# Retention attention plus two rounds of routed expert feed-forward

A Trainium2 kernel in raw Bass, and a series of changes to it. Each change is traced through the code, then its result is given.

The kernel runs 16 slots on five engine queues. Slot `i` does the expert feed-forward of one 512-row item and the retention of one 256-row batch, while `prep_transpose`, `prep_logits`, `router` and `prep_combine` get item `i + 1` ready; the eight items pass twice, the second round reading what the first stored. TensorE multiplies into eight PSUM banks, where `up` and `down` serve the experts, `pp` serves preparation and finish, and `m0`, `m1` and `yy` serve retention. ScalarE and VectorE empty the banks, GpSimd does powers and the expert sums, and the sync queue moves data. All order between engines comes from hand-counted semaphores: `at(i, per_slot, nth)` turns an item and a step into the count to wait for.

## The inputs

The reference program's inputs, by name, type and shape:

~~~text
L0_attn_x: float32 [16, 256, 128]
L0_attn_W_q: float32 [128, 128]
L0_attn_W_k: float32 [128, 128]
L0_attn_W_v: float32 [128, 128]
L0_attn_W_o: float32 [128, 128]
L0_attn_gn_weight: float32 [128]
L0_attn_gn_bias: float32 [128]
L0_ffn_norm_w: float32 [128]
L0_ffn_w_macro: float32 [4, 128]
L0_ffn_w_micro: float32 [4, 2, 128]
L0_ffn_w1: float32 [8, 256, 128]
L0_ffn_w2: float32 [8, 128, 256]
~~~

## The kernel

This version passes the check below. Parts that the changes do not touch are left out, as marked.

~~~python
from contextlib import ExitStack
import concourse.bass as bass
from concourse import mybir
F32 = mybir.dt.float32
F32R = mybir.dt.float32r
ALU = mybir.AluOpType
ACT = mybir.ActivationFunctionType
AX_X = mybir.AxisListType.X
P = 128
B, T, D = 16, 256, 128
H = 16
DH = D // H
GH = 4
G = H // GH
TB = T // P
ITEM = 512
TI = ITEM // P
NI = B * T // ITEM
SLOTS = 2 * NI
E = 8
NG, PG = 4, 2
F = 256
FC = F // P
K = E * FC
LAG = 3
RING = 4
NR = NG + E
LN_EPS = 1e-5
RMS_EPS = 1e-6
TOPK_EPS = 1e-9
LNC = NI
LNT = B * T // P // LNC
CONST = {}
# ... lines 34 to 39 left out
NCONST = _at
NFIRST = CONST["qdecay"][0]
WGROUPS = 2 + 2 * K // 4
LN_BEFORE = 3
ROUTER_OPS = 24
V_COPIES = 3
QK_OPS = 3
GN_OPS = 10
def constants():
    import numpy as np
    c = np.zeros((P, NCONST), np.float32)
    def put(name, a):
        lo, hi = CONST[name]
        c[:, lo:hi] = np.asarray(a, np.float64).reshape(a.shape[0], -1)
# ... lines 54 to 56 left out
    t = np.arange(T)[None, :]
    put("ident", np.eye(P))
    put("causal", np.triu(np.ones((P, P))))
    same = (head[:, None] == head[None, :]).astype(float)
# ... lines 61 to 68 left out
    put("earlier", np.tile((np.arange(NG)[:, None] > np.arange(NG)[None, :]).astype(float)[None], (P, 1, 1)))
    put("wins_needed", np.tile(np.arange(NG)[None] - 1.0, (P, 1)))
    put("minus_half", np.full((P, 8), -0.5))
    return c
def at(i, per_slot, nth):
    return i * per_slot + nth
def wait(eng, sem, value):
    if isinstance(value, int) and value <= 0:
        return
    eng.wait_ge(sem, value)
def program(nc, x, w_q, w_k, w_v, w_o, gn_weight, gn_bias, norm_w, w_macro, w_micro, w1, w2, const, out):
    z_dram = nc.dram_tensor("z_rounds", (2 * NI * ITEM, D), F32, kind="Internal").ap()
    xa_dram = nc.dram_tensor("x_plus_attn", (B * T, D), F32, kind="Internal").ap()
    c_dram = nc.dram_tensor("combine", (SLOTS * E * TI, P), F32, kind="Internal").ap()
    x_rows = x.rearrange("b t d -> (b t) d")
    out_rows = out.rearrange("b t d -> (b t) d")
    def item_rows(rows, i):
        return rows[bass.ds(i * ITEM, ITEM), :].rearrange("(t p) d -> p t d", p=P)
    def batch_rows(rows, b):
        return rows[bass.ds(b * T, T), :].rearrange("(t p) d -> p t d", p=P)
    with ExitStack() as ctx:
        def sb(name, shape, dt=F32):
            return ctx.enter_context(nc.sbuf_tensor(name, shape, dt))
        def bank(name):
            return ctx.enter_context(nc.psum_tensor(name, [P, 512], F32))
        def sem(name):
            return ctx.enter_context(nc.semaphore(name))
        cst = sb("cst", [P, NCONST])
        def const_of(name):
            return cst[:, CONST[name][0]:CONST[name][1]]
        ident = const_of("ident")
        vecs = sb("vecs", [P, 3])
        norm_col, gnw_col, gnb_col = (vecs[:, n:n + 1] for n in range(3))
        wnat = sb("wnat", [P, 4, D])
        rnat = sb("rnat", [NR, D])
        wT = sb("wT", [P, 4, D])
        rhi = sb("rhi", [P, P], F32R)
# ... lines 106 to 112 left out
        w2nat_sb = sb("w2nat", [P, E, F])
        w2nat = w2nat_sb[:]
        def w2nat_block(c):
            return w2nat_sb[:, c // FC, (c % FC) * P:(c % FC + 1) * P]
        stats = sb("stats", [P, LNC, LNT, 6])
        ln = sb("ln", [P, LNC, 6, LNT])
        zt = sb("zt", [P, TI, D])
        zn = sb("zn", [P, TI, D])
        ms = sb("ms", [P, 2, TI])
        rstd = sb("rstd", [P, TI])
        zhi = sb("zhi", [P, 2, ITEM], F32R)
        zlo = sb("zlo", [P, 2, ITEM], F32R)
        lgT = sb("lgT", [P, ITEM])
        logit = sb("logit", [P, TI, NR])
        rt = sb("rt", [P, 24, TI * NG])
        beats = sb("beats", [P, 3, TI, NG, NG])
        combine = sb("combine_tok", [P, NG, PG, TI])
        combine_T = sb("combine_T", [E * TI, P])
        cbc = sb("cbc", [P, 2, E, ITEM])
        hf = sb("hf", [P, RING, ITEM])
        hhi = sb("hhi", [P, RING, ITEM], F32R)
        hlo = sb("hlo", [P, RING, ITEM], F32R)
        prod = sb("prod", [P, 2, ITEM])
        acc = sb("acc", [P, 2, ITEM])
        base = sb("base", [P, TI, D])
        xa_in = sb("xa_in", [P, TI, D])
        res = sb("res", [P, TI, D])
        xt = sb("xt", [P, TB, D])
        xres = sb("xres", [P, TB, D])
# ... lines 142 to 149 left out
        A = sb("A", [P, TB, G, GH, P])
# ... lines 151 to 158 left out
        down = [bank(f"down{n}") for n in range(2)]
        m0, m1, pp, yy = bank("m0"), bank("m1"), bank("pp"), bank("yy")
        wbank = up + down
        s_const0 = sem("s_const0")
# ... lines 163 to 192 left out
        s_lgT = sem("s_lgT")
        s_lgT_sb = sem("s_lgT_sb")
        s_logit = sem("s_logit")
        s_logit_sb = sem("s_logit_sb")
        s_router = sem("s_router")
        s_tanh = sem("s_tanh")
# ... lines 199 to 231 left out
        def slots_of(eng, slot, pairs_alone=0):
            slot(0, 0, first=True)
            with eng.Fori(0, NI // 2) as it:
                slot(it * 2 + 1, 1)
                slot(it * 2 + 2, 0)
            with eng.Fori(NI // 2, NI - 1 - pairs_alone) as it:
                slot(it * 2 + 1, 1, second=True)
                slot(it * 2 + 2, 0, second=True)
            for i in range(SLOTS - 1 - 2 * pairs_alone, SLOTS - 1):
                slot(i, i % 2, second=True)
            slot(SLOTS - 1, 1, second=True, last=True)
        block = ctx.enter_context(nc.Block())
        @block.sync
        def _(sp):
# ... lines 246 to 256 left out
            def store_piece(n):
                sp.wait_ge(s_ln, n + 1)
                sp.dma_start(z_pieces[n], xall[:, n]).then_inc(s_z_stored, 16)
            store_piece(0)
            def load_item(j, stored):
                sp.wait_ge(s_zn, at(j, 1, 0))
                sp.wait_ge(s_z_stored, stored * 16)
                sp.dma_start(zt[:], item_rows(z_dram, j)).then_inc(s_zt, 16)
            def spread(j, par, prods):
                sp.wait_ge(s_cT_sb, at(j, 1, 1))
                rows = c_dram[bass.ds(j * (E * TI), E * TI), :]
                sp.dma_start(rows, combine_T[:]).then_inc(s_c_stored, 16)
                wait(sp, s_prod, prods)
                sp.wait_ge(s_c_stored, at(j, 16, 16))
                flat = rows.rearrange("(o r) p -> o (r p)", o=1).broadcast_to([P, E * ITEM])
                sp.dma_start(cbc[:, par].rearrange("p e t -> p (e t)"), flat).then_inc(s_cbc, 16)
# ... lines 273 to 275 left out
            def finish_loads(i, second):
                sp.dma_start(base[:], item_rows(z_dram, i)).then_inc(s_base, 16)
                if second:
                    sp.wait_ge(s_xa_stored, (i - NI) * 32 + 32)
                    sp.dma_start(xa_in[:], item_rows(xa_dram, i - NI)).then_inc(s_xa_in, 16)
            def finish_store(i, second):
                if second:
                    sp.wait_ge(s_fin_out, at(i - NI, 1, 1))
                else:
                    sp.wait_ge(s_fin_sum, at(i, 1, 1))
                dst = item_rows(out_rows, i - NI) if second else item_rows(z_dram, i + NI)
                sp.dma_start(dst, res[:]).then_inc(s_z_stored, 16)
            def store_retention(b):
                sp.wait_ge(s_wo_sb, at(b, 1, 1))
                sp.dma_start(batch_rows(xa_dram, b), xa_out[:]).then_inc(s_xa_stored, 16)
            def slot(i, par, first=False, second=False, last=False):
                if not first:
                    finish_loads(i - 1, second)
                if not last:
                    sp.wait_ge(s_xT, at(i, 1, 1))
                    if first:
                        sp.wait_ge(s_z_stored, 16)
                    sp.dma_start(xt[:], batch_rows(z_dram, i + 1)).then_inc(s_xt, 16)
                if not first:
                    store_retention(i - 1)
                    sp.dma_start(xres[:], batch_rows(x_rows, i)).then_inc(s_xres, 16)
                if not last and not (isinstance(i, int) and i == SLOTS - 2):
                    load_item(i + 2, LN_BEFORE if first else LNC + i - 1)
                if first:
                    for n in range(LN_BEFORE, LNC):
                        store_piece(n)
                else:
                    finish_store(i - 1, second)
                if not last:
                    spread(i + 1, 1 - par, at(i, E, 0))
            slots_of(sp, slot, pairs_alone=1)
            store_retention(B - 1)
            finish_loads(SLOTS - 1, True)
            finish_store(SLOTS - 1, True)
            sp.wait_ge(s_z_stored, 16 * (LNC + SLOTS))
            sp.wait_ge(s_xa_stored, 16 * B)
            sp.wait_ge(s_c_stored, 16 * SLOTS)
        @block.tensor
        def _(pe):
            pe.wait_ge(s_const0, 16)
            def weights(n):
# ... lines 322 to 325 left out
                if n == 0:
                    pe.wait_ge(s_wnat, 64)
                    for m in range(4):
                        mm = pe.transpose(o[:, m * P:(m + 1) * P], wnat[:, m, :], ident)
                elif n == 1:
                    pe.wait_ge(s_rnat, 32)
                    mm = pe.transpose(o[:, 0:NR], rnat[:, :], ident[0:NR, 0:NR])
                else:
                    pe.wait_ge(s_w1nat if n < 2 + K // 4 else s_w2nat, 16)
                    for m in range(4):
                        c = (n - 2) * 4 + m
                        src = w1nat[:, c, :] if c < K else w2nat_block(c - K)
                        mm = pe.transpose(o[:, m * P:(m + 1) * P], src, ident)
                mm.then_inc(s_wtp, 1)
            def prep_transpose(j, par):
                pe.wait_ge(s_zn, at(j, 1, 1))
                wait(pe, s_cT_sb, at(j, 1, 0))
                for t in range(TI):
                    mm = pe.transpose(pp[:, t * P:(t + 1) * P], zn[:, t, :], ident)
                mm.then_inc(s_zT, 1)
            def prep_logits(j, par):
                pe.wait_ge(s_zlo, at(j, 1, 1))
                pe.matmul(pp[:, :], rhi[:], zhi[:, par, :], start=True, stop=False)
                pe.matmul(pp[:, :], rlo[:], zhi[:, par, :], start=False, stop=False)
                pe.matmul(pp[:, :], rhi[:], zlo[:, par, :], start=False, stop=True).then_inc(s_lgT, 1)
            def prep_logits_back(j):
                pe.wait_ge(s_lgT_sb, at(j, 1, 1))
                for t in range(TI):
                    mm = pe.transpose(pp[:, t * P:(t + 1) * P], lgT[:, t * P:(t + 1) * P], ident)
                mm.then_inc(s_logit, 1)
            def prep_combine(j):
                pe.wait_ge(s_router, at(j, ROUTER_OPS, ROUTER_OPS))
                pe.transpose(pp[0:E * TI, 0:P], combine[:].rearrange("p g k t -> p (g k t)"), ident)\
                    .then_inc(s_cT, 1)
            def expert_up(i, par, k):
                if k == 0:
                    pe.wait_ge(s_zlo, at(i, 1, 1))
                wait(pe, s_hhi, at(i, K, k - 1))
                o = up[k % 2][:, :]
                pe.matmul(o, w1hi[:, k, :], zhi[:, par, :], start=True, stop=False)
                pe.matmul(o, w1lo[:, k, :], zhi[:, par, :], start=False, stop=False)
                pe.matmul(o, w1hi[:, k, :], zlo[:, par, :], start=False, stop=True).then_inc(s_up, 1)
            def expert_down(i, k):
                e, first = k // FC, k % FC == 0
                pe.wait_ge(s_hlo, at(i, K, k + 1))
                if first:
                    wait(pe, s_prod, at(i, E, e - 1))
                o = down[e % 2][:, :]
                pe.matmul(o, w2hi[:, k, :], hhi[:, k % RING, :], start=first, stop=False)
                pe.matmul(o, w2lo[:, k, :], hhi[:, k % RING, :], start=False, stop=False)
                pe.matmul(o, w2hi[:, k, :], hlo[:, k % RING, :], start=False, stop=not first)\
                    .then_inc(s_down, 1)
            def finish(i, par):
                pe.wait_ge(s_acc, at(i, E - 1, E - 1))
                pe.wait_ge(s_logit_sb, min(i + 3, SLOTS) if isinstance(i, int) else at(i, 1, 3))
                for t in range(TI):
                    mm = pe.transpose(pp[:, t * P:(t + 1) * P], acc[:, par, t * P:(t + 1) * P], ident)
                mm.then_inc(s_fin, 1)
            def ret_transpose(i):
                if isinstance(i, int) and i == 0:
                    pe.wait_ge(s_ln, 1)
                else:
                    pe.wait_ge(s_xt, at(i - 1, 16, 16))
                wait(pe, s_A, at(i, TB * G, 0))
                src = xall[:, 0] if isinstance(i, int) and i == 0 else xt
                for t in range(TB):
                    mm = pe.transpose(m0[:, t * P:(t + 1) * P], src[:, t, :], ident)
                mm.then_inc(s_xT, 1)
            def ret_qk(i):
                pe.wait_ge(s_xT_sb, at(i, 1, 1))
                pe.matmul(m1[:, 0:T], wT[:, 0, :], xT[:], start=True, stop=True)
                pe.matmul(m1[:, T:2 * T], wT[:, 1, :], xT[:], start=True, stop=True).then_inc(s_qk, 1)
            def ret_vk(i):
                for t in range(TB):
                    mm = pe.matmul(m0[:, t * T:(t + 1) * T], xT[:, t * P:(t + 1) * P],
                                   wT[:, 1:3, :].rearrange("p a n -> p (a n)"), start=True, stop=True)
                mm.then_inc(s_vk, 1)
            def ret_state(i):
                pe.wait_ge(s_k0, at(i, 1, 1))
                pe.wait_ge(s_v_sb, at(i, V_COPIES, V_COPIES))
                pe.wait_ge(s_qk_sb, at(i, QK_OPS, QK_OPS))
                pe.matmul(m1[:, 0:P], k0[:], v0[:], start=True, stop=True).then_inc(s_state, 1)
            def ret_score(i, t, g):
                o = (m0, m1)[g % 2]
                if t == 0 and g == 1:
                    pe.wait_ge(s_state_sb, at(i, 1, 1))
                n = t * G + g
                if n >= 2:
                    pe.wait_ge(s_A, at(i, TB * G, n - 1))
                rows = slice(32 * g, 32 * g + 32)
                pe.matmul(o[:, :], kT[rows, t * P:(t + 1) * P], qblk[rows, :, t * P:(t + 1) * P],
                          start=True, stop=True, tile_position=(32 * g, 0)).then_inc(s_score, 1)
            def ret_av(i, t):
                pe.wait_ge(s_A, at(i, TB * G, (t + 1) * G))
                o = yy[:, t * P:(t + 1) * P]
                if t == 0:
                    wait(pe, s_wo_sb, at(i, 1, 0))
                else:
                    pe.matmul(o, state[:], q1[:], start=True, stop=False, skip_group_check=True)
                for h in range(GH):
                    for g in range(G):
                        mm = pe.matmul(yy[32 * g:32 * g + 32, t * P:(t + 1) * P],
                                       vpad[:, t, g, h, :, :].rearrange("p a b -> p (a b)"),
                                       A[:, t, g, h, :], start=(t == 0 and h == 0), stop=(h == GH - 1),
                                       tile_position=(0, 32 * g), skip_group_check=True)
                mm.then_inc(s_av, 1)
            def ret_head_mean(i):
                pe.wait_ge(s_gn, at(i, GN_OPS, 6))
                pe.matmul(yy[:, T:T + 2], const_of("headmean"), ghm[:], start=True, stop=True)\
                    .then_inc(s_gn_ps, 1)
            def ret_out(i):
                pe.wait_ge(s_yn, at(i, 1, 1))
                for t in range(TB):
                    mm = pe.matmul(yy[:, T + t * P:T + (t + 1) * P], ynT[:, t * P:(t + 1) * P], wT[:, 3, :],
                                   start=True, stop=True)
                mm.then_inc(s_wo, 1)
            for n in range(4):
                weights(n)
# ... lines 444 to 456 left out
            def slot(i, par, first=False, second=False, last=False):
                for k in range(K):
                    expert_up(i, par, k)
                    if k >= LAG:
                        expert_down(i, k - LAG)
                    elif not first:
                        expert_down(i - 1, k - LAG + K)
                    if k == 0:
                        ret_transpose(i)
                    if k == 1:
                        ret_qk(i)
                    if k == 2:
                        ret_vk(i)
                    if k == 1 and not first:
                        ret_head_mean(i - 1)
                    if k == 4:
                        ret_state(i)
                    if k == 6 and not first:
                        ret_out(i - 1)
                    if not last:
                        if k == 3:
                            prep_transpose(i + 1, 1 - par)
                        if k == 5:
                            prep_logits(i + 1, 1 - par)
                        if k == 6:
                            prep_logits_back(i + 1)
                    if k == 9 and not first:
                        finish(i - 1, 1 - par)
                    if 5 <= k < 5 + TB * G:
                        ret_score(i, (k - 5) // G, (k - 5) % G)
                    if k == 10:
                        ret_av(i, 0)
                    if k == 14:
                        ret_av(i, 1)
                    if k == 13 and not last:
                        if not first:
                            pe.wait_ge(s_fin_sum, at(i, 1, 0))
                        prep_combine(i + 1)
            slots_of(pe, slot)
            for k in range(K - LAG, K):
                expert_down(SLOTS - 1, k)
            ret_head_mean(B - 1)
            ret_out(B - 1)
            finish(SLOTS - 1, 1)
        @block.scalar
        def _(act):
            act.dma_start(rnat[0:NG, :], w_macro).then_inc(s_rnat, 16)
            act.dma_start(rnat[NG:NR, :], w_micro.rearrange("g e d -> (g e) d")).then_inc(s_rnat, 16)
            act.dma_start(vecs[:, 0:1], norm_w.rearrange("(p o) -> p o", o=1)).then_inc(s_vecs, 16)
            act.dma_start(vecs[:, 1:2], gn_weight.rearrange("(p o) -> p o", o=1)).then_inc(s_vecs, 16)
            act.dma_start(vecs[:, 2:3], gn_bias.rearrange("(p o) -> p o", o=1)).then_inc(s_vecs, 16)
            act.dma_start(w1nat[:], w1.rearrange("e (c p) d -> p (e c) d", p=P)).then_inc(s_w1nat, 16)
            act.dma_start(w2nat, w2.rearrange("e d f -> d e f")).then_inc(s_w2nat, 16)
            def weights(n):
# ... lines 511 to 513 left out
                elif n == 1:
                    act.wait_ge(s_zero, 2)
                    dst, src = rhi[:, 0:NR], wbank[1][:, 0:NR]
                else:
                    c = (n - 2) * 4
                    dst = (w1hi[:, c:c + 4, :] if c < K else w2hi[:, c - K:c - K + 4, :])\
                        .rearrange("p a n -> p (a n)")
                    src = wbank[n % 4][:, :]
                act.activation(dst, src, ACT.Copy).then_inc(s_whi, 1)
            def prep_high(j, par):
                act.wait_ge(s_zT, at(j, 1, 1))
                wait(act, s_up, at(j, K, -K))
                act.activation(zhi[:, par, :], pp[:, :], ACT.Copy, scale=norm_col).then_inc(s_zhi, 1)
            def prep_logits(j):
                act.wait_ge(s_lgT, at(j, 1, 1))
                act.activation(lgT[:], pp[:, :], ACT.Copy).then_inc(s_lgT_sb, 1)
            def router_tanh(j):
                act.wait_ge(s_router, at(j, ROUTER_OPS, 5))
                act.activation(rt[:, 6, :], rt[:, 5, :], ACT.Tanh, scale=0.5).then_inc(s_tanh, 1)
                act.activation(rt[:, 7, :], rt[:, 3, :], ACT.Abs).then_inc(s_tanh, 1)
                act.wait_ge(s_tanh, at(j, 3, 2))
                act.activation(rt[:, 8, :], rt[:, 7, :], ACT.Tanh, scale=0.5).then_inc(s_tanh, 1)
            def prep_combine(j):
                act.wait_ge(s_cT, at(j, 1, 1))
                wait(act, s_c_stored, at(j, 16, 0))
                act.activation(combine_T[:], pp[0:E * TI, 0:P], ACT.Copy).then_inc(s_cT_sb, 1)
            def hidden(i, k):
                act.wait_ge(s_up, at(i, K, k + 1))
                wait(act, s_hlo, at(i, K, k + 1 - RING))
                act.activation(hf[:, k % RING, :], up[k % 2][:, :], ACT.Silu).then_inc(s_hf, 1)
                wait(act, s_down, at(i, K, k + 1 - RING))
                act.activation(hhi[:, k % RING, :], up[k % 2][:, :], ACT.Silu).then_inc(s_hhi, 1)
            def ret_xT(i):
                act.wait_ge(s_xT, at(i, 1, 1))
                wait(act, s_vk, at(i, 1, 0))
                act.activation(xT[:], m0[:, 0:T], ACT.Copy).then_inc(s_xT_sb, 1)
            def ret_v(i):
                act.wait_ge(s_vk, at(i, 1, 1))
                wait(act, s_av, at(i, TB, 0))
                for t in range(TB):
                    src = m0[:, t * T + P:(t + 1) * T].rearrange("p (g h d) -> p g h d", g=G, h=GH)
                    flat = vpad[:, t].rearrange("p g h a d -> p g (h a) d")[:, :, ::GH + 1, :]
                    act.activation(flat, src, ACT.Copy).then_inc(s_v_sb, 1)
                act.activation(v0[:], m0[:, P:T], ACT.Copy).then_inc(s_v_sb, 1)
            def ret_norm(i):
                act.wait_ge(s_gn, at(i, GN_OPS, GN_OPS))
                wait(act, s_wo, at(i, 1, 0))
                act.activation(ynT[:], yy[:, 0:T], ACT.Identity, scale=gv[:, 2:3], bias=gv[:, 3:4])\
                    .then_inc(s_yn, 1)
# ... lines 563 to 571 left out
            router_tanh(0)
            weights(8)
            weights(9)
            prep_combine(0)
            act.wait_ge(s_zero, 3)
            def slot(i, par, first=False, second=False, last=False):
                for k in range(K):
                    hidden(i, k)
                    if k == 0:
                        ret_xT(i)
                    if k == 2:
                        ret_v(i)
                    if k == 4 and not first:
                        ret_norm(i - 1)
                    if not last:
                        if k == 3:
                            prep_high(i + 1, 1 - par)
                        if k == 5:
                            prep_logits(i + 1)
                        if k == 8:
                            router_tanh(i + 1)
                        if k == 13:
                            prep_combine(i + 1)
            slots_of(act, slot)
            ret_norm(B - 1)
        @block.vector
        def _(dve):
            ops = LNT + 6
            def layernorm(c):
                def need(n):
                    dve.wait_ge(s_ln_step, at(c, ops, n))
                dve.wait_ge(s_xall[c], 16)
# ... lines 604 to 620 left out
                for t in range(LNT):
                    last = dve.tensor_scalar(xall[:, c, t, :], xall[:, c, t, :], ln[:, c, 5, t:t + 1],
                                             ln[:, c, 0, t:t + 1], ALU.subtract, ALU.mult)
                last.then_inc(s_ln, 1)
            def weights(n):
                dve.wait_ge(s_whi, n + 1)
                c = (n - 2) * 4
                if n == 1:
                    dst, src, hi = rlo[:, 0:NR], wbank[1][:, 0:NR], rhi[:, 0:NR]
                else:
                    his, los = (w1hi, w1lo) if c < K else (w2hi, w2lo)
                    dst, hi = (a[:, c % K:c % K + 4, :].rearrange("p a n -> p (a n)") for a in (los, his))
                    src = wbank[n % 4][:, :]
                dve.tensor_tensor(dst, src, hi.bitcast(F32), ALU.subtract).then_inc(s_wlo, 1)
# ... lines 635 to 637 left out
            def prep_mean_square(j):
                dve.wait_ge(s_sq, at(j, 1, 1))
                dve.tensor_reduce(ms[:, 0, :], zn[:], AX_X, ALU.add).then_inc(s_ms, 1)
                dve.wait_ge(s_ms, at(j, 2, 1))
                dve.tensor_scalar(ms[:, 1, :], ms[:, 0, :], 1.0 / D, RMS_EPS, ALU.mult, ALU.add)\
                    .then_inc(s_ms, 1)
            def prep_low(j, par):
                dve.wait_ge(s_zhi, at(j, 1, 1))
                dve.scalar_tensor_tensor(out=zlo[:, par, :], in0=pp[:, :], scalar=norm_col,
                                         in1=zhi[:, par, :].bitcast(F32), op0=ALU.mult, op1=ALU.subtract)\
                    .then_inc(s_zlo, 1)
            def prep_logits(j):
                dve.wait_ge(s_logit, at(j, 1, 1))
                dve.tensor_copy(logit[:], pp[:, :].rearrange("p (t c) -> p t c", t=TI)[:, :, 0:NR])\
                    .then_inc(s_logit_sb, 1)
            def row(n):
                return rt[:, n, :].rearrange("p (t g) -> p t g", t=TI)
            def one(n):
                return rt[:, n, 0:TI]
            def wide(ap):
                return ap.unsqueeze(2).broadcast_to([P, TI, NG])
            def router(j, part):
                m = logit[:, :, 0:NG]
                u = logit[:, :, NG:NR].rearrange("p t (g k) -> p t g k", k=PG)
                def need(n):
                    dve.wait_ge(s_router, at(j, ROUTER_OPS, n))
                if part == 0:
                    dve.wait_ge(s_logit_sb, at(j, 1, 1))
                    dve.tensor_reduce(one(0), m, AX_X, ALU.max).then_inc(s_router, 1)
                    dve.tensor_tensor(beats[:, 0], m.unsqueeze(3).broadcast_to([P, TI, NG, NG]),
                                      m.unsqueeze(2).broadcast_to([P, TI, NG, NG]), ALU.is_gt)\
                        .then_inc(s_router, 1)
                    dve.tensor_tensor(row(3), u[:, :, :, 0], u[:, :, :, 1], ALU.subtract)\
# ... lines 671 to 676 left out
                    early = const_of("earlier").rearrange("p (o i j) -> p o i j", o=1, i=NG)\
                        .broadcast_to([P, TI, NG, NG])
                    dve.tensor_tensor(beats[:, 1], beats[:, 0], early, ALU.mult).then_inc(s_router, 1)
                if part == 1:
# ... lines 681 to 686 left out
                    dve.tensor_tensor(row(10), row(9),
                                      const_of("wins_needed").unsqueeze(1).broadcast_to([P, TI, NG]),
                                      ALU.is_ge).then_inc(s_router, 1)
                if part == 2:
# ... lines 691 to 728 left out
            def low(i, k):
                dve.wait_ge(s_hhi, at(i, K, k + 1))
                wait(dve, s_down, at(i, K, k + 1 - RING))
                dve.tensor_tensor(hlo[:, k % RING, :], hf[:, k % RING, :],
                                  hhi[:, k % RING, :].bitcast(F32), ALU.subtract).then_inc(s_hlo, 1)
            def weigh(i, par, e):
                dve.wait_ge(s_down, at(i, K, FC * (e + 1)))
                if e == 0:
                    dve.wait_ge(s_cbc, at(i, 16, 16))
                    dst = acc[:, par, :]
                else:
                    wait(dve, s_acc, at(i, E - 1, e - 2) if e >= 2 else at(i, E - 1, 0))
                    dst = prod[:, e % 2, :]
                dve.tensor_tensor(dst, down[e % 2][:, :], cbc[:, par, e, :], ALU.mult).then_inc(s_prod, 1)
            def finish(i, second):
                dve.wait_ge(s_fin, at(i, 1, 1))
                dve.wait_ge(s_base, at(i, 16, 16))
                dve.wait_ge(s_z_stored, (i + LNC) * 16)
                flat = res[:].rearrange("p t d -> p (t d)")
                dve.tensor_tensor(flat, pp[:, :], base[:].rearrange("p t d -> p (t d)"), ALU.add)\
                    .then_inc(s_fin_sum, 1)
                if second:
                    dve.wait_ge(s_fin_sum, at(i, 1, 1))
                    dve.wait_ge(s_xa_in, at(i - NI, 16, 16))
                    dve.tensor_tensor(flat, flat, xa_in[:].rearrange("p t d -> p (t d)"), ALU.add)\
                        .then_inc(s_fin_out, 1)
            def ret_qk(i):
                dve.wait_ge(s_qk, at(i, 1, 1))
                wait(dve, s_av, at(i, TB, 0))
                dve.tensor_tensor(qblk[:], m1[:, 0:T].unsqueeze(1).broadcast_to([P, GH, T]),
                                  const_of("qdecay").rearrange("p (h t) -> p h t", h=GH), ALU.mult)\
                    .then_inc(s_qk_sb, 1)
                dve.tensor_tensor(q1[:], m1[:, P:T], const_of("qdecay_plain"), ALU.mult).then_inc(s_qk_sb, 1)
                dve.tensor_tensor(kT[:], m1[:, T:2 * T], const_of("kdecay"), ALU.mult).then_inc(s_qk_sb, 1)
            def ret_k0(i):
                dve.wait_ge(s_v_sb, at(i, V_COPIES, V_COPIES))
                dve.tensor_tensor(k0[:], m0[:, 0:P], const_of("kdecay_tok"), ALU.mult).then_inc(s_k0, 1)
            def ret_state(i):
                dve.wait_ge(s_state, at(i, 1, 1))
                dve.tensor_tensor(state[:], m1[:, 0:P], const_of("headmask"), ALU.mult)\
                    .then_inc(s_state_sb, 1)
            def ret_mask(i, n):
                dve.wait_ge(s_score, at(i, TB * G, n + 1))
                t, g = n // G, n % G
                src = (m0, m1)[g % 2][:, :].rearrange("p (h q) -> p h q", h=GH)
                dve.tensor_tensor(A[:, t, g], src, const_of("causal").unsqueeze(1).broadcast_to([P, GH, P]),
                                  ALU.mult).then_inc(s_A, 1)
            def ret_stats(i):
# ... lines 777 to 787 left out
                dve.scalar_tensor_tensor(out=ghm[:, 1:2], in0=gsq[:, 2:3], scalar=0.5, in1=gsq[:, 1:2],
                                         op0=ALU.mult, op1=ALU.add).then_inc(s_gn, 1)
            def ret_var(i):
                dve.wait_ge(s_gn_ps, at(i, 1, 1))
                dve.tensor_copy(gmv[:], yy[:, T:T + 2]).then_inc(s_gn_mean, 1)
                dve.wait_ge(s_gn_mean, at(i, 1, 1))
                dve.tensor_tensor(gv[:, 0:1], gmv[:, 0:1], gmv[:, 0:1], ALU.mult).then_inc(s_gn, 1)
                dve.wait_ge(s_gn, at(i, GN_OPS, 7))
                dve.scalar_tensor_tensor(out=gv[:, 1:2], in0=gmv[:, 1:2], scalar=LN_EPS, in1=gv[:, 0:1],
                                         op0=ALU.add, op1=ALU.subtract).then_inc(s_gn, 1)
            def ret_affine(i):
                dve.wait_ge(s_gn_pow, at(i, 1, 1))
                dve.tensor_tensor(gv[:, 2:3], gst[:, 0:1], gnw_col, ALU.mult).then_inc(s_gn, 1)
                dve.wait_ge(s_gn, at(i, GN_OPS, 9))
                dve.tensor_tensor(gst[:, 1:2], gmv[:, 0:1], gv[:, 2:3], ALU.mult).then_inc(s_gn_ms, 1)
                dve.wait_ge(s_gn_ms, at(i, 1, 1))
                dve.tensor_tensor(gv[:, 3:4], gnb_col, gst[:, 1:2], ALU.subtract).then_inc(s_gn, 1)
            def ret_residual(i):
                dve.wait_ge(s_wo, at(i, 1, 1))
                dve.wait_ge(s_xres, at(i, 16, 16))
                wait(dve, s_xa_stored, at(i, 16, 0))
                dve.tensor_tensor(xa_out[:].rearrange("p t d -> p (t d)"), yy[:, T:2 * T],
                                  xres[:].rearrange("p t d -> p (t d)"), ALU.add).then_inc(s_wo_sb, 1)
# ... lines 811 to 815 left out
            dve.wait_ge(s_vecs, 48)
            prep_low(0, 0)
            weights(4)
            weights(5)
            layernorm(1)
            prep_logits(0)
            router(0, 0)
            weights(6)
            router(0, 1)
            weights(7)
            router(0, 2)
            weights(8)
            router(0, 3)
            weights(9)
            router(0, 4)
            layernorm(2)
            def slot(i, par, first=False, second=False, last=False):
                for k in range(K):
                    low(i, k)
                    if k % 2 == 0:
                        if k >= 4:
                            weigh(i, par, (k - 4) // 2)
                        elif not first:
                            weigh(i - 1, 1 - par, E - 2 + k // 2)
                    if k == 0 and not last:
                        prep_mean_square(i + 1)
                    if k == 1:
                        ret_qk(i)
                    if k == 2 and not first:
                        ret_var(i - 1)
                    if k == 4 and not first:
                        ret_affine(i - 1)
                    if k == 2:
                        ret_k0(i)
                    if k == 4:
                        ret_state(i)
                    if k == 3 and not last:
                        prep_low(i + 1, 1 - par)
                    if k == 7 and not first:
                        ret_residual(i - 1)
                    if 5 <= k < 5 + TB * G:
                        ret_mask(i, k - 5)
                    if not last:
                        if k == 6:
                            prep_logits(i + 1)
                        if 7 <= k < 12:
                            router(i + 1, k - 7)
                    if k == 9 and not first:
                        finish(i - 1, second)
                    if first and k >= 4 and k % 2 == 1 and LN_BEFORE + (k - 5) // 2 < LNC:
                        layernorm(LN_BEFORE + (k - 5) // 2)
                ret_stats(i)
            slots_of(dve, slot)
            ret_var(B - 1)
            ret_affine(B - 1)
            weigh(SLOTS - 1, 1, E - 2)
            weigh(SLOTS - 1, 1, E - 1)
            ret_residual(B - 1)
            finish(SLOTS - 1, True)
        @block.gpsimd
        def _(pool):
            half = const_of("minus_half")
            pool.wait_ge(s_const0, 16)
            def layernorm(c):
                pool.wait_ge(s_ln_var, c + 1)
                pool.wait_ge(s_ln_step, at(c, LNT + 6, LNT + 6))
                pool.tensor_tensor(ln[:, c, 0, :], ln[:, c, 4, :], half[:, 0:LNT], ALU.pow)\
                    .then_inc(s_ln_pow, 1)
            def source(j):
                return xall[:, j] if isinstance(j, int) and j < 2 else zt
            def prep_square(j):
                if isinstance(j, int) and j < 2:
                    pool.wait_ge(s_ln, j + 1)
                else:
                    pool.wait_ge(s_zt, at(j - 2, 16, 16))
                wait(pool, s_zT, at(j, 1, 0))
                pool.tensor_tensor(zn[:], source(j)[:], source(j)[:], ALU.mult).then_inc(s_sq, 1)
            def prep_norm(j):
                pool.wait_ge(s_ms, at(j, 2, 2))
                pool.tensor_tensor(rstd[:], ms[:, 1, :], half[:, 0:TI], ALU.pow).then_inc(s_rstd, 1)
                pool.wait_ge(s_rstd, at(j, 1, 1))
                pool.tensor_tensor(zn[:], source(j)[:], rstd[:].unsqueeze(2).broadcast_to([P, TI, D]), ALU.mult)\
                    .then_inc(s_zn, 1)
            def add(i, par, e):
                pool.wait_ge(s_prod, at(i, E, e + 1))
                if e > 1:
                    pool.wait_ge(s_acc, at(i, E - 1, e - 1))
                pool.tensor_tensor(acc[:, par, :], acc[:, par, :], prod[:, e % 2, :], ALU.add)\
                    .then_inc(s_acc, 1)
            layernorm(0)
            prep_square(0)
            prep_norm(0)
            for c in range(1, LN_BEFORE):
                layernorm(c)
            def group_norm(b):
                pool.wait_ge(s_gn, at(b, GN_OPS, 8))
                pool.tensor_tensor(gst[:, 0:1], gv[:, 1:2], half[:, 0:1], ALU.pow).then_inc(s_gn_pow, 1)
            def slot(i, par, first=False, second=False, last=False):
                if not last:
                    prep_square(i + 1)
                if not first:
                    add(i - 1, 1 - par, E - 2)
                if not last:
                    prep_norm(i + 1)
                if not first:
                    group_norm(i - 1)
                if not first:
                    add(i - 1, 1 - par, E - 1)
                for e in range(1, E - 2):
                    if first:
                        layernorm(LN_BEFORE + e - 1)
                    add(i, par, e)
            slots_of(pool, slot)
            group_norm(B - 1)
            add(SLOTS - 1, 1, E - 2)
            add(SLOTS - 1, 1, E - 1)
_INS = ["L0_attn_x", "L0_attn_W_q", "L0_attn_W_k", "L0_attn_W_v", "L0_attn_W_o", "L0_attn_gn_weight",
        "L0_attn_gn_bias", "L0_ffn_norm_w", "L0_ffn_w_macro", "L0_ffn_w_micro", "L0_ffn_w1", "L0_ffn_w2"]
def kernel(**inputs):
# ... lines 935 to 940 left out
    for name in _INS:
        a = _np.ascontiguousarray(inputs[name])
        arrays[f"in_{name}_dram"] = a
        args.append(nc.dram_tensor(f"in_{name}_dram", a.shape, _mybir.dt.from_np(a.dtype), kind="ExternalInput").ap())
    arrays["constants_dram"] = constants()
    args.append(nc.dram_tensor("constants_dram", (P, NCONST), F32, kind="ExternalInput").ap())
    args.append(nc.dram_tensor("out_0_dram", (B, T, D), F32, kind="ExternalOutput").ap())
# ... lines 948 to 951 left out
~~~

## The check

Each version is built for the chip and then run in the instruction-level simulator with its race detector on. The run must end, and the outputs must be finite and agree with the reference within bounds. A version can fail by a data race (a PSUM bank conflict among them), a semaphore race, a deadlock, NaN or inf, wrong values, a read of memory that it has not written, or a refusal by the build. The simulator fills memory that was never written with NaN and refuses most reads of bytes that still belong to an earlier tile.

## Change 1, to the kernel above

~~~diff
--- before.py
+++ after.py
@@ -122,7 +122,7 @@
         rstd = sb("rstd", [P, TI])
         zhi = sb("zhi", [P, 2, ITEM], F32R)
         zlo = sb("zlo", [P, 2, ITEM], F32R)
-        lgT = sb("lgT", [P, ITEM])
+        lgT = sb("lgT", [NR, ITEM])
         logit = sb("logit", [P, TI, NR])
         rt = sb("rt", [P, 24, TI * NG])
         beats = sb("beats", [P, 3, TI, NG, NG])
@@ -351,7 +351,8 @@
             def prep_logits_back(j):
                 pe.wait_ge(s_lgT_sb, at(j, 1, 1))
                 for t in range(TI):
-                    mm = pe.transpose(pp[:, t * P:(t + 1) * P], lgT[:, t * P:(t + 1) * P], ident)
+                    mm = pe.transpose(pp[:, t * NR:(t + 1) * NR], lgT[:, t * P:(t + 1) * P],
+                                      ident[0:NR, 0:NR])
                 mm.then_inc(s_logit, 1)
             def prep_combine(j):
                 pe.wait_ge(s_router, at(j, ROUTER_OPS, ROUTER_OPS))
@@ -492,10 +493,10 @@
                         if not first:
                             pe.wait_ge(s_fin_sum, at(i, 1, 0))
                         prep_combine(i + 1)
+                ret_head_mean(i)
             slots_of(pe, slot)
             for k in range(K - LAG, K):
                 expert_down(SLOTS - 1, k)
-            ret_head_mean(B - 1)
             ret_out(B - 1)
             finish(SLOTS - 1, 1)
         @block.scalar
@@ -526,7 +527,7 @@
                 act.activation(zhi[:, par, :], pp[:, :], ACT.Copy, scale=norm_col).then_inc(s_zhi, 1)
             def prep_logits(j):
                 act.wait_ge(s_lgT, at(j, 1, 1))
-                act.activation(lgT[:], pp[:, :], ACT.Copy).then_inc(s_lgT_sb, 1)
+                act.activation(lgT[:], pp[0:NR, :], ACT.Copy).then_inc(s_lgT_sb, 1)
             def router_tanh(j):
                 act.wait_ge(s_router, at(j, ROUTER_OPS, 5))
                 act.activation(rt[:, 6, :], rt[:, 5, :], ACT.Tanh, scale=0.5).then_inc(s_tanh, 1)
@@ -648,8 +649,7 @@
                     .then_inc(s_zlo, 1)
             def prep_logits(j):
                 dve.wait_ge(s_logit, at(j, 1, 1))
-                dve.tensor_copy(logit[:], pp[:, :].rearrange("p (t c) -> p t c", t=TI)[:, :, 0:NR])\
-                    .then_inc(s_logit_sb, 1)
+                dve.tensor_copy(logit[:].rearrange("p t c -> p (t c)"), pp[:, 0:TI * NR]).then_inc(s_logit_sb, 1)
             def row(n):
                 return rt[:, n, :].rearrange("p (t g) -> p t g", t=TI)
             def one(n):
@@ -837,29 +837,30 @@
                             weigh(i, par, (k - 4) // 2)
                         elif not first:
                             weigh(i - 1, 1 - par, E - 2 + k // 2)
-                    if k == 0 and not last:
+                    if k == 0 and not first:
+                        ret_var(i - 1)
+                    if k == 1 and not last:
                         prep_mean_square(i + 1)
                     if k == 1:
+                        if not first:
+                            ret_affine(i - 1)
                         ret_qk(i)
-                    if k == 2 and not first:
-                        ret_var(i - 1)
-                    if k == 4 and not first:
-                        ret_affine(i - 1)
                     if k == 2:
                         ret_k0(i)
+                    if k == 3:
+                        ret_state(i)
                     if k == 4:
-                        ret_state(i)
-                    if k == 3 and not last:
-                        prep_low(i + 1, 1 - par)
-                    if k == 7 and not first:
-                        ret_residual(i - 1)
+                        if not last:
+                            prep_low(i + 1, 1 - par)
+                        if not first:
+                            ret_residual(i - 1)
                     if 5 <= k < 5 + TB * G:
                         ret_mask(i, k - 5)
                     if not last:
-                        if k == 6:
+                        if k == 7:
                             prep_logits(i + 1)
-                        if 7 <= k < 12:
-                            router(i + 1, k - 7)
+                        if 8 <= k < 13:
+                            router(i + 1, k - 8)
                     if k == 9 and not first:
                         finish(i - 1, second)
                     if first and k >= 4 and k % 2 == 1 and LN_BEFORE + (k - 5) // 2 < LNC:
~~~

The change narrows `lgT` to `NR` partitions, packs the transposed logits in `pp`, calls `ret_head_mean` at the slot's end instead of after the loop and reorders the VectorE steps. Two things are to be checked: whether the transposes through `ident[0:NR, 0:NR]` put every logit where `prep_logits` copies it, and whether VectorE's waits on `s_state` and `s_wo` at `k == 3` and `k == 4` close no cycle with TensorE.

`lgT` has 12 rows. Transpose t turns its 12 by 128 block into columns 12t to 12t + 11 of `pp`, and the copy takes `pp[:, 0:TI * NR]`, 48 columns, in the `(t c)` order of `logit`. Every logit lands in place.

VectorE's `ret_state(i)` at `k == 3` needs TensorE's at `k == 4`, which asks VectorE for `ret_qk`, `ret_k0` and `low(i, 1)`, all earlier. `ret_residual(i - 1)` needs `ret_out(i - 1)` at `k == 6`; the way there takes `low(i, 3)` and `prep_low(i + 1)`, which stand before it. No circle closes.

The call of `ret_head_mean(i - 1)` at `k == 1` remains beside the new one. The end of slot 0 raises `s_gn_ps` to 1, which releases `ret_var(0)`, now at `k == 0` of slot 1. TensorE's second `ret_head_mean(0)` waits only for `s_gn` at 6, from `ret_stats(0)`; `expert_down(0, 14)` ahead of it needs `s_hlo` 15 and `s_prod` 6, from slot 0. It may write `yy[:, T:T + 2]` during VectorE's copy, a bank collision even with equal values.

Verdict: it fails with a data race.

Result: the version failed with a data race.

~~~text
PsumBankConflict: PSUM bank conflict (core 0): PE WRITE(yy) and the earlier DVE READ(yy) both use PSUM bank 7, partitions 0-31, and nothing orders them: the earlier instruction is DVE instruction #232 and engine PE is only synchronized with DVE instructions through #229. Two engines may not access one 2048-byte PSUM bank within the same 32-partition quadrant at the same time, reads included and whether or not their bytes overlap (here partitions 0-127 on DVE and 0-127 on PE): the bank is one single-ported RAM per partition and the hardware does not arbitrate. On trn2 the NEFF runs to completion and NRT reports TRAINIUM_NC_ERROR_TYPE_PSUM_COLLISION (NRT_EXEC_COMPLETED_WITH_ERR, code 1004), a colliding read can return corrupted data and a colliding Activation or DVE write is mostly dropped; measured for every pairing of a PE write, an Activation read or write and a DVE read or write in one block, clean across quadrants and across banks. Order the two with a semaphore wait, or put them on different banks. (neuron-cc's scheduler fences such pairs, in a pass concourse does not run; Tile serializes the accesses to each PSUM bank.)
[cut]
~~~

## Change 2, to the kernel above

~~~diff
--- before.py
+++ after.py
@@ -467,18 +467,16 @@
                         ret_qk(i)
                     if k == 2:
                         ret_vk(i)
-                    if k == 1 and not first:
-                        ret_head_mean(i - 1)
-                    if k == 4:
+                    if k == 3:
                         ret_state(i)
-                    if k == 6 and not first:
+                    if k == 4 and not first:
                         ret_out(i - 1)
                     if not last:
-                        if k == 3:
+                        if k == 4:
                             prep_transpose(i + 1, 1 - par)
-                        if k == 5:
+                        if k == 6:
                             prep_logits(i + 1, 1 - par)
-                        if k == 6:
+                        if k == 7:
                             prep_logits_back(i + 1)
                     if k == 9 and not first:
                         finish(i - 1, 1 - par)
@@ -492,6 +490,7 @@
                         if not first:
                             pe.wait_ge(s_fin_sum, at(i, 1, 0))
                         prep_combine(i + 1)
+                ret_head_mean(i)
             slots_of(pe, slot)
             for k in range(K - LAG, K):
                 expert_down(SLOTS - 1, k)
@@ -581,14 +580,14 @@
                         ret_xT(i)
                     if k == 2:
                         ret_v(i)
-                    if k == 4 and not first:
+                    if k == 1 and not first:
                         ret_norm(i - 1)
                     if not last:
-                        if k == 3:
+                        if k == 4:
                             prep_high(i + 1, 1 - par)
-                        if k == 5:
+                        if k == 6:
                             prep_logits(i + 1)
-                        if k == 8:
+                        if k == 9:
                             router_tanh(i + 1)
                         if k == 13:
                             prep_combine(i + 1)
@@ -837,29 +836,30 @@
                             weigh(i, par, (k - 4) // 2)
                         elif not first:
                             weigh(i - 1, 1 - par, E - 2 + k // 2)
-                    if k == 0 and not last:
+                    if k == 0 and not first:
+                        ret_var(i - 1)
+                    if k == 1 and not last:
                         prep_mean_square(i + 1)
                     if k == 1:
+                        if not first:
+                            ret_affine(i - 1)
                         ret_qk(i)
-                    if k == 2 and not first:
-                        ret_var(i - 1)
-                    if k == 4 and not first:
-                        ret_affine(i - 1)
                     if k == 2:
                         ret_k0(i)
+                    if k == 3:
+                        ret_state(i)
                     if k == 4:
-                        ret_state(i)
-                    if k == 3 and not last:
-                        prep_low(i + 1, 1 - par)
-                    if k == 7 and not first:
-                        ret_residual(i - 1)
+                        if not last:
+                            prep_low(i + 1, 1 - par)
+                        if not first:
+                            ret_residual(i - 1)
                     if 5 <= k < 5 + TB * G:
                         ret_mask(i, k - 5)
                     if not last:
-                        if k == 6:
+                        if k == 7:
                             prep_logits(i + 1)
-                        if 7 <= k < 12:
-                            router(i + 1, k - 7)
+                        if 8 <= k < 13:
+                            router(i + 1, k - 8)
                     if k == 9 and not first:
                         finish(i - 1, second)
                     if first and k >= 4 and k % 2 == 1 and LN_BEFORE + (k - 5) // 2 < LNC:
@@ -914,11 +914,10 @@
                 if not last:
                     prep_square(i + 1)
                 if not first:
+                    group_norm(i - 1)
                     add(i - 1, 1 - par, E - 2)
                 if not last:
                     prep_norm(i + 1)
-                if not first:
-                    group_norm(i - 1)
                 if not first:
                     add(i - 1, 1 - par, E - 1)
                 for e in range(1, E - 2):
~~~

The change moves the retention tail and router preparation to other steps on four engines, with `ret_head_mean(i)` ending each TensorE slot and `ret_head_mean(B - 1)` kept after the loop. Two things are to be checked: whether the waits joining `ret_var`, `group_norm`, `ret_affine` and `ret_norm` form no cycle, and whether every write of `yy[:, T:T + 2]` is ordered against `ret_var`'s read of it.

`ret_var(i - 1)` at `k == 0` waits for `s_gn_ps` at i and brings `s_gn` to 10(i - 1) + 8. `group_norm(i - 1)` waits for that behind `prep_square(i + 1)` alone. `ret_affine(i - 1)` at `k == 1` takes `s_gn_pow` at i, and `ret_norm(i - 1)` takes `s_gn` at 10i after `hidden(i, 1)`. None of these four waits for a later one.

Inside the slots `s_gn_ps` reaches i with item `i - 1`'s only matmul. The next writer of those columns, `ret_out(i - 1)`, waits for `s_yn`, which follows `ret_affine` and so the copy.

Item 15 has two matmuls. The one ending slot 15 makes count 16 and releases `ret_var(B - 1)`. TensorE goes on through nine `expert_down` matmuls, whose `s_hlo` counts up to 256 and `s_prod` count 126 come from before `ret_stats(15)`. Then `ret_head_mean(B - 1)` waits for `s_gn` at 156, already true, and makes count 17, for which nobody waits. Its write of `yy[:, T:T + 2]` and VectorE's read of it have no order.

Verdict: it fails with a data race.

Result: the version failed with a data race.

~~~text
PsumBankConflict: PSUM bank conflict (core 0): DVE READ(yy) and the earlier PE WRITE(yy) both use PSUM bank 7, partitions 0-31, and nothing orders them: the earlier instruction is PE instruction #2640 and engine DVE is only synchronized with PE instructions through #2630. Two engines may not access one 2048-byte PSUM bank within the same 32-partition quadrant at the same time, reads included and whether or not their bytes overlap (here partitions 0-127 on PE and 0-127 on DVE): the bank is one single-ported RAM per partition and the hardware does not arbitrate. On trn2 the NEFF runs to completion and NRT reports TRAINIUM_NC_ERROR_TYPE_PSUM_COLLISION (NRT_EXEC_COMPLETED_WITH_ERR, code 1004), a colliding read can return corrupted data and a colliding Activation or DVE write is mostly dropped; measured for every pairing of a PE write, an Activation read or write and a DVE read or write in one block, clean across quadrants and across banks. Order the two with a semaphore wait, or put them on different banks. (neuron-cc's scheduler fences such pairs, in a pass concourse does not run; Tile serializes the accesses to each PSUM bank.)
[cut]
~~~

## Change 3, to the kernel above

~~~diff
--- before.py
+++ after.py
@@ -467,18 +467,16 @@
                         ret_qk(i)
                     if k == 2:
                         ret_vk(i)
-                    if k == 1 and not first:
-                        ret_head_mean(i - 1)
-                    if k == 4:
+                    if k == 3:
                         ret_state(i)
-                    if k == 6 and not first:
+                    if k == 4 and not first:
                         ret_out(i - 1)
                     if not last:
-                        if k == 3:
+                        if k == 4:
                             prep_transpose(i + 1, 1 - par)
-                        if k == 5:
+                        if k == 6:
                             prep_logits(i + 1, 1 - par)
-                        if k == 6:
+                        if k == 7:
                             prep_logits_back(i + 1)
                     if k == 9 and not first:
                         finish(i - 1, 1 - par)
@@ -492,10 +490,10 @@
                         if not first:
                             pe.wait_ge(s_fin_sum, at(i, 1, 0))
                         prep_combine(i + 1)
+                ret_head_mean(i)
             slots_of(pe, slot)
             for k in range(K - LAG, K):
                 expert_down(SLOTS - 1, k)
-            ret_head_mean(B - 1)
             ret_out(B - 1)
             finish(SLOTS - 1, 1)
         @block.scalar
@@ -581,14 +579,14 @@
                         ret_xT(i)
                     if k == 2:
                         ret_v(i)
-                    if k == 4 and not first:
+                    if k == 1 and not first:
                         ret_norm(i - 1)
                     if not last:
-                        if k == 3:
+                        if k == 4:
                             prep_high(i + 1, 1 - par)
-                        if k == 5:
+                        if k == 6:
                             prep_logits(i + 1)
-                        if k == 8:
+                        if k == 9:
                             router_tanh(i + 1)
                         if k == 13:
                             prep_combine(i + 1)
@@ -837,22 +835,23 @@
                             weigh(i, par, (k - 4) // 2)
                         elif not first:
                             weigh(i - 1, 1 - par, E - 2 + k // 2)
-                    if k == 0 and not last:
+                    if k == 0 and not first:
+                        ret_var(i - 1)
+                    if k == 1 and not last:
                         prep_mean_square(i + 1)
                     if k == 1:
+                        if not first:
+                            ret_affine(i - 1)
                         ret_qk(i)
-                    if k == 2 and not first:
-                        ret_var(i - 1)
-                    if k == 4 and not first:
-                        ret_affine(i - 1)
                     if k == 2:
                         ret_k0(i)
+                    if k == 3:
+                        ret_state(i)
                     if k == 4:
-                        ret_state(i)
-                    if k == 3 and not last:
-                        prep_low(i + 1, 1 - par)
-                    if k == 7 and not first:
-                        ret_residual(i - 1)
+                        if not last:
+                            prep_low(i + 1, 1 - par)
+                        if not first:
+                            ret_residual(i - 1)
                     if 5 <= k < 5 + TB * G:
                         ret_mask(i, k - 5)
                     if not last:
@@ -914,11 +913,10 @@
                 if not last:
                     prep_square(i + 1)
                 if not first:
+                    group_norm(i - 1)
                     add(i - 1, 1 - par, E - 2)
                 if not last:
                     prep_norm(i + 1)
-                if not first:
-                    group_norm(i - 1)
                 if not first:
                     add(i - 1, 1 - par, E - 1)
                 for e in range(1, E - 2):
~~~

The change moves the retention tail and `pp` preparation steps on four engines, leaving VectorE's `prep_logits` at `k == 6` and `router` from `k == 7`. Two things are to be checked: whether VectorE can wait at `k == 6` for the `s_logit` that TensorE raises at `k == 7` without a cycle, and whether `group_norm(i - 1)`, placed before `add(i - 1, 1 - par, E - 2)`, needs nothing that this add releases.

At `k == 6` of slot `i` VectorE waits for `s_logit` at i + 2. On its way to `prep_logits_back(i + 1)` at `k == 7` TensorE asks for `s_hlo` 16i + 5, `s_prod` 8i + 1, `s_state_sb` i + 1 and `s_zlo` i + 2. VectorE raises these in `low(i, 4)`, `weigh` of expert 0, `ret_state(i)` and `prep_low(i + 1)`, by `k == 4`. ScalarE's copy into `lgT` follows `hidden(i, 6)`, which needs `s_hlo` 16i + 3, from `low(i, 2)`. The `ret_score` of `k == 7` with its `s_A` wait stands behind the transposes. VectorE's stop holds back nothing that they need.

`group_norm(i - 1)` waits for `s_gn` at 10(i - 1) + 8, from `ret_var(i - 1)` at `k == 0`. Ahead of that on VectorE is `weigh` of expert 6, which needs `s_acc` 7(i - 1) + 4, four adds of GpSimd's slot `i - 1`. `add(i - 1, 1 - par, E - 2)` makes 7(i - 1) + 6, first awaited by GpSimd's own next add. ScalarE's way to `router_tanh(i + 1)` at `k == 9` asks VectorE, besides the router's own first five operations, at most for `low(i, 5)` and `ret_mask(i, 1)`, so the router parts from `k == 7` on may wait for it. The 16 head means match `ret_var`'s counts 1 to 16 singly.

Verdict: it passes the check.

Result: the version passed the check.
